# A change to a kernel

A Trainium2 kernel in raw Bass. Each change is traced through the code before it is run; then its result is given, and at the end why.

## The inputs

From the reference program:

~~~python
kernel_name = 'mk_gnn_preln_d2_gnn_r8_378f46'
~~~

The reference program's inputs, by name, type and shape:

~~~text
x: float32 [6250, 128]
src: int32 [200000]
dst: int32 [200000]
edge_attr_128: float32 [200000, 128]
L0_gnn_msg_W1: float32 [384, 128]
L0_gnn_msg_b1: float32 [128]
L0_gnn_msg_W2: float32 [128, 128]
L0_gnn_msg_b2: float32 [128]
L0_gnn_upd_W1: float32 [256, 128]
L0_gnn_upd_b1: float32 [128]
L0_gnn_upd_W2: float32 [128, 128]
L0_gnn_upd_b2: float32 [128]
L0_gnn_ln_gamma: float32 [128]
L0_gnn_ln_beta: float32 [128]
L1_gnn_W_l: float32 [128, 128]
L1_gnn_b_l: float32 [128]
L1_gnn_W_r: float32 [128, 128]
L1_gnn_b_r: float32 [128]
L1_gnn_att: float32 [4, 32]
L1_gnn_bias: float32 [128]
~~~

## The kernel

This version passes the check below. Parts that the changes do not touch are left out, as marked.

~~~python
from contextlib import ExitStack
import concourse.bass as bass
from concourse import mybir
F32 = mybir.dt.float32
BF16 = mybir.dt.bfloat16
I32 = mybir.dt.int32
I16 = mybir.dt.int16
U8 = mybir.dt.uint8
ALU = mybir.AluOpType
ACT = mybir.ActivationFunctionType
P = 128
J = 4
EG = P * J
W = 32
H = 4
U = 8
NTB = 7
# ... lines 18 to 20 left out
DEEP = 12
AHEAD = 6
# ... lines 23 to 28 stand in the diff
FRONT = 2
TINY = 1e-16
# ... lines 31 to 34 left out
def after(eng, sem, count):
    if isinstance(count, int) and count <= 0:
        return
    eng.wait_ge(sem, count)
def hold(eng, sem, count):
    if isinstance(count, int) and count <= 0:
        return
    eng.wait_ge(sem, count)
    if not isinstance(count, int):
        eng.sem_inc(GATES[str(eng.engine)], 1)
# ... lines 45 to 50 left out
        rnd = rnd - 1
# ... lines 52 to 54 left out
def rounds(eng, n_groups, body, drain):
    full, rest = n_groups // U, n_groups % U
    for rnd in range(full):
# ... lines 58 to 61 left out
        last = full if rest else full - 1
        body(last, range(rest or U, (rest or U) + drain), rest or U)
def staged(eng, n, late, body):
    first = min(n, late + 1)
# ... lines 66 to 74 left out
def gnn_program(nc, t):
    N = t["x"].shape[0]
    E = t["src"].shape[0]
    NT = -(-N // P)
    NI = -(-NT // NTB)
    NT = NI * NTB
    NP = NT * P + W
    NW = NP // W
    NR = -(-E // (EG * U))
    G = NR * U
    NBLK = -(-G // P)
    while G % NBLK:
        NBLK += 1
    GB = G // NBLK
    LAST = N - (N // P) * P
    assert N < SENTINEL and SENTINEL < 2 ** 15 and GB <= P and GB * J <= 512
    k = Kit()
    k.N, k.E, k.NT, k.NI, k.NP, k.NW = N, E, NT, NI, NP, NW
    k.NR, k.G, k.NBLK, k.GB, k.LAST = NR, G, NBLK, GB, LAST
    k.groups = -(-E // EG)
    k.tiles = -(-N // P)
    k.timely = min((k.groups - LATE - 1) // U, k.tiles)
    k.ahead = min(k.NT - 1, NR)
    assert k.groups % U == U - 1 and FRONT < LEAD <= FRONT + CH and LEAD * 3 <= 16 and NR - 1 <= NT
    assert k.tiles >= NR - 4 and NR > 4
    with ExitStack() as ctx:
        def sb(name, shape, dt):
            return ctx.enter_context(nc.sbuf_tensor(name, shape, dt))
        def sem(name):
            return ctx.enter_context(nc.semaphore(name))
        def dram(name, shape, dt):
            return nc.dram_tensor(name, shape, dt).ap()
        k.tab_a = dram("tab_a", [NP, P], F32)
        k.tab_b = dram("tab_b", [NP, P], F32)
        k.tab_b3 = dram("tab_b3", [NP + LEAD * P, 3, P], BF16)
# ... lines 110 to 117 stand in the diff
        k.acc = sb("acc", [P, 2, NP], F32)
        k.src_t = sb("src_t", [P, G + U, J], I32)
# ... lines 120 to 127 left out
        k.ident = sb("ident", [P, P], F32)
# ... lines 129 to 144 left out
        k.lone = sb("lone", [P, 2, P], F32)
# ... lines 146 to 150 left out
        k.ids = [w[0:1, :].bitcast(I32) for w in (k.wl, k.wr)]
        k.places = [w[0:1, 0:P].bitcast(I32) for w in (k.gen_base, k.gen_win_id)]
# ... lines 153 to 167 left out
        k.bias = sb("bias", [P, 1], F32)
# ... lines 169 to 172 left out
        k.bank = [ctx.enter_context(nc.psum_tensor(f"bank{i}", [P, 512], F32)) for i in range(8)]
        for eng in (nc.tensor, nc.vector, nc.scalar, nc.gpsimd, nc.sync):
            GATES[str(eng.engine)] = sem("gate_" + str(eng.engine).split(".")[-1].lower())
        with ExitStack() as live:
            sems = Sems(nc, live)
            k.both = sems.named("t_ones t_masks t_pen t_zp t_z02 t_z t_ep t_mg t_a t_turned t_at t_cd t_ndp t_gap t_drop t_s "
                                "t_acc t_tiny t_den t_rec t_v t_neg t_elu t_exp t_tp t_o t_out m_ones")
            with ExitStack() as begin:
                early = Sems(nc, begin)
                k.first = prelude_sems(early, k)
                with ExitStack() as other:
                    slow = Sems(nc, other)
                    k.slow = {"x": slow.named(X_SEMS, "x"), "b": slow.named(B_SEMS), "y": slow.named(Y_SEMS, "y")}
# ... lines 186 to 192 stand in the diff
                @block.sync
                def _(sp):
# ... lines 195 to 205 left out
                def _(pool):
# ... lines 207 to 217 left out
                def _(pe):
# ... lines 219 to 229 left out
                def _(act):
# ... lines 231 to 241 left out
                def _(dve):
# ... lines 243 to 252 left out
            sems.all += early.all + slow.all
            sems.clear()
# ... lines 255 to 259 left out
def prelude_sems(sems, k):
    s = sems.named("s_pool s_src s_dst s_conv s_acc s_wt s_zt s_tops s_tp s_tcopy s_permout s_chain s_wtc s_w2t "
                   "s_w2p s_basep s_cnt s_flagp s_flag s_w1 a_xp z_acc z_bp z_b z_st a_var a_sd a_nm a_xn a_tp "
                   "a_ht a_ap a_a a_bp a_b a_hi a_r a_mid a_lo")
    s_x = [sems.one(f"s_x{n}") for n in range(len([c for c in XCUT if c < k.NT]))]
    s_ast = [sems.one(f"a_ast{q}") for q in range(2)]
    s_bst = [sems.one(f"a_bst{q}") for q in range(2)]
    return s, s_x, s_ast, s_bst
def meet(eng, k, times):
    eng.drain().then_inc(k.s_meet, 1)
    eng.wait_ge(k.s_meet, 5 * times)
class Sems:
# ... lines 272 to 276 left out
    def named(self, names, tag=""):
        return {n: self.one(tag + n) for n in names.split()}
    def clear(self):
        with self.nc.Block() as block:
            @block.sync
            def _(sp):
                nums = sorted({one.num for one in self.all})
                first = nums[0]
                for a, b in zip(nums, nums[1:] + [None]):
                    if b != a + 1:
                        sp.sem_clear(range(first, a + 1))
                        first = b
XCUT = (0, 4, 8, 16, 24, 32, 40)
CH = 4
def prelude(nc, t, k, ctx, sems, ring, xn, at, r1, spare, stats):
    E, G, GB, NBLK, NT = k.E, k.G, k.GB, k.NBLK, k.NT
# ... lines 293 to 299 left out
    def sb(name, shape, dt=F32):
        return ctx.enter_context(nc.sbuf_tensor(name, shape, dt))
# ... lines 302 to 322 left out
    def first(c):
# ... lines 324 to 326 left out
    def tiles(c):
# ... lines 328 to 332 left out
    n_x = [16 * ((min(b, nt) > a) + (bool(k.LAST) and a <= nt < b)) for a, b in zip(cuts, cuts[1:])]
# ... lines 334 to 340 left out
    def row_loads(eng, v, name, loaded_rows):
# ... lines 342 to 347 left out
        if rest:
            b, r = full // GB, full % GB
            eng.dma_start(rows_i[r:r + 1, v, b, 0:rest],
                          t[name][full * EG:E].rearrange("(a e) -> a e", a=1)).then_inc(loaded_rows, 16)
    def col(name):
# ... lines 353 to 372 left out
    def first_sync(sp):
# ... lines 374 to 378 left out
        def load_nodes(n):
# ... lines 380 to 383 left out
            if k.LAST and a <= nt < b:
                sp.dma_start(k.X[0:k.LAST, nt, :], t["x"][nt * P:k.N, :]).then_inc(s_x[n], 16)
# ... lines 386 to 390 left out
        many = len(cuts) - 1
# ... lines 392 to 404 left out
        for c in range(1, NC):
            for dst, src in small[per * (c - 1):per * c]:
                sp.dma_start(dst, src).then_inc(s["s_wt"], 16)
# ... lines 408 to 411 left out
        for dst, src in tops:
            sp.dma_start(dst, src).then_inc(s["s_tops"], 16)
# ... lines 414 to 430 left out
    def general_rows_vector(dve):
        dve.memset(k.acc[:, :, P:], 0.0).then_inc(s["z_acc"], 1)
# ... lines 433 to 444 left out
    def first_scalar(act):
# ... lines 446 to 448 left out
        for n in range(NC + 3):
# ... lines 450 to 457 left out
            if 0 <= n - 1 < NC:
# ... lines 459 to 461 left out
                for q in range(CH - SCALED if size(c) == CH else size(c)):
                    i = c * CH + q
                    last = act.activation(xn[c % 2][:, q, :], k.X[:, i, :], ACT.Identity, scale=rs[:, i:i + 1],
                                          bias=nm[:, i:i + 1])
# ... lines 466 to 480 left out
    def first_gpsimd(pool):
# ... lines 482 to 503 left out
        pool.memset(k.acc[:, :, 0:P], 0.0).then_inc(s["s_acc"], 1)
        def scale(c):
# ... lines 506 to 531 left out
    def first_tensor(pe):
# ... lines 533 to 589 left out
        pe.transpose(p_w[:, 2 * P:3 * P], k.w2[:], k.ident[:]).then_inc(s["s_wtc"], 1)
# ... lines 591 to 596 left out
    def first_vector(dve):
# ... lines 598 to 607 left out
        dve.memset(k.X[:, k.N // P:, :], 0.0).then_inc(s["s_zt"], 1)
# ... lines 609 to 611 left out
        for n in range(steps):
            if n < NC:
                dve.wait_ge(s_x[loaded(n)], n_x[loaded(n)])
# ... lines 615 to 673 left out
            if n == 13:
# ... lines 675 to 684 left out
                dve.tensor_reduce(cnt[:, 7:8], cnt[:, 0:7], mybir.AxisListType.X, ALU.add).then_inc(s["s_cnt"], 1)
# ... lines 686 to 715 left out
def store_tables(eng, stored, rows, tables):
    for (tab, buf) in tables:
        eng.dma_start(tab[bass.ds(rows, NTB * P), :].rearrange("(t p) d -> p t d", p=P), buf).then_inc(stored, 16)
def edge_slots(ctx, nc, sems, tag, slots, marks, deep=U):
    def sb(name, shape, dt):
        return ctx.enter_context(nc.sbuf_tensor(f"{tag}_{name}", shape, dt))
    r = Kit()
    r.ring = sb("ring", [P, slots, J, P], F32)
    r.deep = deep
    r.got = [r.ring[:, u] for u in range(deep)]
    r.rows = [sb(f"rows{n}", [marks, 2, EG], I16) for n in range(U // 2)]
    r.row = [r.rows[u // 2][:, u % 2, :] for u in range(U)]
    r.win = [sb(f"win{u}", [3 * W, P], BF16) for u in range(U)]
    r.s_got = [sems.one(f"{tag}_got{u}") for u in range(deep)]
    r.s_in = [sems.one(f"{tag}_in{u}") for u in range(U)]
    return r
def window_starts(nc, eng, k, rnd, starts):
    if rnd not in starts:
        many = min(U, k.groups - rnd * U)
        _, values = nc.values_load_multi_w_load_instructions(
            k.base_i[0:1, rnd * U:rnd * U + many], engines=[eng.engine], min_val=0, max_val=k.NP - W,
            skip_runtime_bounds_check_because="base is clamped to 0 and NP - W where it is made")
        starts[rnd] = values
    return starts[rnd]
def load_rows(sp, k, r, g, u, marks):
# ... lines 741 to 748 stand in the diff
    n, i = (g + SOONER + 1) // V, (g + SOONER + 1) % V
    if i or not picked(k, n * V + V - 1):
        return
    first = U // V
    act.wait_ge(m["m_ids"], 16 * (n - first + 1))
    after(act, m["m_picked_v"], (n - 1 - first) * V)
    after(act, m["m_picked_s"], (n - 1 - first) * V)
    act.activation(k.places[n % 2], k.ids[n % 2], ACT.Copy, scale=4.0, bias=float(k.ht_at)
                   ).then_inc(m["m_places"], 1)
def pick_columns(nc, eng, k, m, g, first, many, move, done):
# ... lines 759 to 761 left out
    if i == 0:
        if n == U // V:
            eng.wait_ge(k.s_ht, k.n_ht)
        eng.wait_ge(m["m_places"], n - U // V + 1)
        after(eng, m["m_hp"], (n - 1) * V if n - 2 >= U // V else 0)
    first += i * PICKED
    _, places = nc.values_load_multi_w_load_instructions(
        k.places[n % 2][:, first:first + many], engines=[eng.engine], min_val=k.ht_at, max_val=k.ht_at + 4 * (k.N - 1),
        skip_runtime_bounds_check_because="src names rows of the node features, as the gathers take it")
    for q in range(many):
        last = move(k.lone[:, n % 2, first + q:first + q + 1].bitcast(U8),
                    k.HT[:].bitcast(U8)[:, bass.ds(places[q] - k.ht_at, 4)])
    last.then_inc(done, 1)
# ... lines 775 to 789 left out
def gather_sources(pool, k, r, s_summed, paces):
    for g in range(k.groups):
        u = g % U
        rows = -(-(k.E - g * EG) // J) if g == k.E // EG else P
        after(pool, s_summed, g - U + 1)
        for j in range(J - picked(k, g)):
# ... lines 796 to 798 left out
            pool.indirect_dma_start(out=r.got[u][0:rows, j, :], out_offset=None, in_=k.tab_a,
                                    in_offset=bass.IndirectOffsetOnAxis(ap=k.src_t[0:rows, g, j:j + 1], axis=0)
                                    ).then_inc(r.s_got[u], 16)
def gather_pairs(pool, k, r, s_turned):
    for g in range(k.groups):
# ... lines 804 to 810 stand in the diff
class General:
    def __init__(self, k, s):
        self.k, self.s = k, s
        self.groups = -(-k.E // EG)
    def each_group(self, eng, body):
        if self.groups > 1:
            with eng.Fori(0, self.groups - 1) as g:
                body(g)
        body(self.groups - 1)
    def each_window(self, eng, g, body):
        with eng.Fori(0, self.k.NW) as w:
            body(w, g * self.k.NW + w)
class Chain:
    def __init__(self, eng, sem, size, step):
        self.eng, self.sem, self.size, self.step, self.n = eng, sem, size, step, 0
    def link(self, ins):
# ... lines 827 to 829 left out
        hold(self.eng, self.sem, self.step * self.size + self.n)
    def done(self):
# ... lines 832 to 836 left out
def general_gathers(pool, ids, got, tables, s_idx, s_got, s_used, g):
    hold(pool, s_idx, 2 * (g + 1))
    for v, table in enumerate(tables):
        for j in range(J):
            pool.indirect_dma_start(out=got[v][:, j, :], out_offset=None, in_=table,
                                    in_offset=bass.IndirectOffsetOnAxis(ap=ids[:, v, j:j + 1], axis=0)
                                    ).then_inc(s_got, 16)
# ... lines 844 to 849 left out
def edges_mlp(nc, t, k, sems):
    G, NR = k.G, k.NR
    ea = t["edge_attr_128"]
    full, rest = k.E // EG, k.E % EG
    with ExitStack() as ctx:
        r = edge_slots(ctx, nc, sems, "m", 2 * U, 3 * W)
        s = sems.named("m_masks m_attrp m_attr m_hp m_sum m_h m_aggp m_agg "
# ... lines 857 to 861 left out
        def sb(name, shape, dt):
            return ctx.enter_context(nc.sbuf_tensor(name, shape, dt))
# ... lines 864 to 874 left out
        tiles = sb("n_tiles", [P, 10, P], F32)
# ... lines 876 to 879 left out
        first_sync, store_early, early_stored, first_scalar, first_gpsimd, first_tensor, first_vector = prelude(
            nc, t, k, ctx, sems, r.ring, [b[:].rearrange("p (t d) -> p t d", d=P) for b in attr_t],
# ... lines 882 to 890 left out
        k.n_tiles, k.n_stored = alone + 1, 16 * (alone + 1)
        both = slice(alone * P, k.tiles * P)
# ... lines 893 to 915 left out
        def pe_pair_summed(pe):
            pe.wait_ge(s["m_agg"], k.groups)
# ... lines 918 to 920 left out
        def pe_pair(pe):
# ... lines 922 to 938 left out
            pe.wait_ge(s["n_al"], 1)
            pe.matmul(pair_p[:, 0:2 * P], lhsT=k.att_wn[:], rhs=pair_zt, start=True, stop=True).then_inc(s["n_m"], 1)
        def act_pair(act):
            act.wait_ge(s["n_var"], alone + 1)
            act.activation(pair_sd, pair_mv[:, :, 1], ACT.Sqrt, bias=k.eps[:, 0:1]).then_inc(s["n_sd"], 1)
            act.wait_ge(s["n_var2"], alone + 1)
            act.activation(pair_sd2, pair_mv2[:, :, 1], ACT.Sqrt, bias=k.eps[:, 0:1]).then_inc(s["n_sd2"], 1)
            act.wait_ge(s["n_hp"], alone + 1)
            act.activation(pair_ht, pair_p[:, 0:2 * P], ACT.Copy).then_inc(s["n_ht"], 1)
            act.wait_ge(s["n_dt"], 1)
            act.activation(pair_zb, pair_p[:, 2 * P:4 * P], ACT.Identity, bias=k.blr[:, 0:1]).then_inc(s["n_zb"], 1)
            act.activation(k.acc[:, 0, both], pair_p[:, 0:2 * P], ACT.Identity, bias=k.bl[:, 0:1]).then_inc(s["n_al"], 1)
            act.wait_ge(s["n_rows"], alone + 2)
            act.activation(pair_r3[:, :, 0, :], pair_rows[:, :, 1, :], ACT.Copy).then_inc(s["n_hi"], 1)
            act.wait_ge(s["n_r1"], alone + 1)
            act.activation(pair_r3[:, :, 1, :], pair_r1, ACT.Copy).then_inc(s["n_mid"], 1)
            act.wait_ge(s["n_m"], alone + 1)
            act.activation(k.acc[:, 1, both], pair_p[:, 0:2 * P], ACT.Copy).then_inc(s["n_mc"], 1)
# ... lines 957 to 960 left out
        def dve_pair_summed(dve):
            dve.wait_ge(s["n_u"], alone + 1)
            dve.wait_ge(s["m_h"], k.groups)
# ... lines 964 to 967 left out
        def dve_pair(dve):
            def link(ins, done, count=alone + 1):
                ins.then_inc(s[done], 1)
                dve.wait_ge(s[done], count)
            dve.wait_ge(s["m_aggp"], k.groups)
# ... lines 973 to 1006 left out
            dve.wait_ge(s["m_hp"], k.groups)
# ... lines 1008 to 1012 left out
            dve.wait_ge(s["n_zb"], alone + 1)
# ... lines 1014 to 1019 left out
        def sp_pair(sp):
            sp.wait_ge(s["n_rows"], alone + 1)
            sp.dma_start(k.tab_l[both, :].rearrange("(t p) d -> p t d", p=P), pair_rows[:, :, 0, :]
                         ).then_inc(s["n_lout"], 16)
# ... lines 1024 to 1038 left out
        def pe_tile(pe, rnd, u):
# ... lines 1040 to 1064 left out
            if u == 6 and b is not None:
                hold(pe, s["n_h2"], b + 1)
                hold(pe, s["n_mc"], b)
                pe.transpose(p_t[:, 0:P], tile_h, k.ident[:]).then_inc(s["n_hp"], 1)
# ... lines 1069 to 1118 left out
                act.activation(tile_zb, p_t[:, P:2 * P], ACT.Identity, bias=k.blr[:, 0:1]).then_inc(s["n_zb"], 1)
# ... lines 1120 to 1165 left out
                dve.tensor_tensor(x_tile(b), x_tile(b), tile_t2, ALU.add).then_inc(s["n_x"], 1)
# ... lines 1167 to 1184 left out
            sp.dma_start(k.tab_l[cols(b), :], tile_rows[:, 0, :]).then_inc(s["n_lout"], 16)
# ... lines 1186 to 1213 left out
        ids = sb("x_ids", [P, 2, J], I32)
        got = [r.got[0], r.got[1]]
# ... lines 1216 to 1395 left out
        def fast_scalar(act):
            def rows(rnd, u, tail):
# ... lines 1398 to 1491 left out
def nodes_middle(nc, t, k, sems):
    N2 = NTB * P
    halves = [slice(0, HALF), slice(HALF, N2)]
    with ExitStack() as ctx:
        s = k.slow["b"]
        def sb(name, shape, dt=F32):
            return ctx.enter_context(nc.sbuf_tensor(name, shape, dt))
# ... lines 1499 to 1524 left out
        def both(buf, first):
# ... lines 1526 to 1528 left out
        def general_path_tensor(pe):
            def body(_, at_):
                i, _, l = at_
# ... lines 1532 to 1583 left out
        def general_path_scalar(act):
            def body(_, at_):
# ... lines 1586 to 1591 left out
                if j is not None:
                    hold(act, s["b_var"], j + 1)
                    act.activation(sd[:], mv[:, :, 1], ACT.Sqrt, bias=k.eps[:, 0:1]).then_inc(s["b_sd"], 1)
# ... lines 1595 to 1599 left out
                if j is not None:
                    hold(act, s["b_nm"], j + 1)
                    for q in range(NTB):
                        last = act.activation(yn[:, q, :], tile_of(2, q), ACT.Identity, scale=rs[:, q:q + 1],
                                              bias=nm[:, q:q + 1])
                    last.then_inc(s["b_yn"], 1)
                if l is not None:
                    hold(act, s["b_xp"], l + 1)
                    hold(act, s["b_kept"], l)
                    for b, cols in enumerate(halves):
                        last = act.activation(xrt[:, cols], k.bank[6 + b][:, 0:HALF], ACT.Identity,
                                              bias=k.br[:, 0:1])
                    last.then_inc(s["b_xr"], 1)
                    for b, cols in enumerate(halves):
                        last = act.activation(xlt[:, cols], k.bank[4 + b][:, 0:HALF], ACT.Identity,
                                              bias=k.bl[:, 0:1])
                    last.then_inc(s["b_xl"], 1)
                if j is not None:
                    hold(act, s["b_var2"], j + 1)
                    act.activation(sd2[:], mv2[:, :, 1], ACT.Sqrt, bias=k.eps[:, 0:1]).then_inc(s["b_sd2"], 1)
# ... lines 1620 to 1625 left out
                if j is not None:
                    hold(act, s["b_nm2"], j + 1)
                    hold(act, s["b_h2p"], j)
                    for q in range(NTB):
                        last = act.activation(h2[:, q, :], k.X[:, bass.ds(j * NTB + q, 1), :], ACT.Relu,
                                              scale=rs2[:, q:q + 1], bias=nm2[:, q:q + 1])
                    last.then_inc(s["b_h2"], 1)
                if l is not None:
# ... lines 1634 to 1639 left out
                    act.activation(r3[:, :, 0, :], rrow[:], ACT.Copy).then_inc(s["b_hi"], 1)
                    hold(act, s["b_r"], l + 1)
                    act.activation(r3[:, :, 1, :], r1[:], ACT.Copy).then_inc(s["b_mid"], 1)
# ... lines 1643 to 1713 left out
        def general_path_gpsimd(pool):
            with pool.Fori(0, k.NI) as l:
                hold(pool, s["b_xl"], l + 1)
                pool.tensor_copy(k.acc[:, 0, bass.ds(l * N2, N2)], xlt[:]).then_inc(s["b_kept"], 1)
# ... lines 1718 to 1735 left out
        return stage
def edges_attention(nc, t, k, sems):
# ... lines 1738 to 1744 stand in the diff
            return ctx.enter_context(nc.sbuf_tensor("t_" + name, shape, dt))
        def ring(name, n, shape, dt=F32):
            return [sb(f"{name}{q}", shape, dt) for q in range(n)]
        hot_t = ring("hot_t", 2, [P, EG], BF16)
        pen = ring("pen", 4, [P, EG])
        z02 = ring("z02", 2, [P, EG])
        zt = ring("zt", 2, [P, EG])
        logit = ring("logit", 2, [P, EG])
        a_row = ring("a_row", 2, [P, EG])
# ... lines 1754 to 1757 left out
        drop = ring("drop", 2, [P, 2, W])
# ... lines 1759 to 1761 left out
        big = sb("big", [P, 1])
        top_n = k.HT
# ... lines 1764 to 1769 stand in the diff
        tiny = sb("tiny", [P, 1])
        n_in = [16 * (2 - u % 2) for u in range(U)]
        def tile_done(b):
            return min((b + 1) * U + LATE, k.groups) if isinstance(b, int) else (b + 1) * U + LATE
        def act_den(act, b, done=0):
            after(act, s["t_acc"], done)
            after(act, s["t_rec"], b)
            act.activation(tile_den[:], k.acc[:, 1, bass.ds(b * P, P)], ACT.Identity, bias=tiny[:, 0:1]
# ... lines 1778 to 1781 left out
        def dve_v(dve, b):
            hold(dve, s["t_rec"], b + 1)
            dve.tensor_tensor(tile_v[:], k.acc[:, 0, bass.ds(b * P, P)], tile_rec[:], ALU.mult).then_inc(s["t_v"], 1)
        def dve_neg(dve, b):
            hold(dve, s["t_v"], b + 1)
            dve.tensor_scalar(tile_neg[:], tile_v[:], k.bias[:, 0:1], 0.0, ALU.add, ALU.min).then_inc(s["t_neg"], 1)
        def act_exp(act, b):
            after(act, s["t_v"], b + 1)
            after(act, s["t_elu"], b)
            act.activation(tile_pos[:], tile_v[:], ACT.Relu, bias=k.bias[:, 0:1])
# ... lines 1792 to 1797 left out
                                     op1=ALU.add).then_inc(s["t_elu"], 1)
        def pe_turn(pe, b):
# ... lines 1800 to 1811 stand in the diff
            sp.dma_start(t["out"][bass.ds(b * P, rows), :], o[0:rows, :]).then_inc(stored, 16)
        looped = max(k.NR - 4, 0)
        rest_tiles = range(looped, k.tiles)
# ... lines 1815 to 1822 left out
        y = gen.s
        y_wide = pen[1]
# ... lines 1825 to 1841 stand in the diff
                    sp.dma_start(top[h * W:(h + 1) * W, :], k.tab_es[h, :].rearrange("(w n) -> n w", n=W)
                                 ).then_inc(y["m0"], 16)
            def group(g):
                sp.dma_start(r.row[0], k.dst_rows[bass.ds(g, 1), :].to_broadcast([P, EG])).then_inc(y["in"], 16)
                hold(sp, y["acc"], (g + 1) * k.NW)
            gen.each_group(sp, group)
        def general_gpsimd(pool):
            gen.each_group(pool, lambda g: general_gathers(pool, ids, got, (k.tab_l, k.tab_r), y["idx"], y["got"],
                                                           y["group"], g))
        def general_tensor(pe):
            def group(g):
                hold(pe, y["got"], 16 * 2 * J * (g + 1))
# ... lines 1854 to 1878 left out
        def general_scalar(act):
            def group(g):
                hold(act, y["zp"], g + 1)
                act.activation(y_z02[:], p_z[0][:], ACT.Copy, scale=SLOPE).then_inc(y["z02"], 1)
                def window(w, step):
                    hold(act, y["drop"], step + 1)
                    act.activation(y_c[:], y_drop[:], ACT.Exp).then_inc(y["c"], 1)
# ... lines 1886 to 1891 left out
        def general_vector(dve):
            dve.memset(k.acc[:, 1, :], 1.0).then_inc(s["t_ones"], 1)
            dve.wait_ge(s["t_ones"], 1)
            dve.wait_ge(y["m0"], 16 * H)
            dve.tensor_scalar(top[:], top[:], -1.0, None, ALU.mult).then_inc(s["t_ones"], 1)
            dve.wait_ge(s["t_ones"], 2)
            def group(g):
# ... lines 1899 to 1903 left out
                def window(w, step):
# ... lines 1905 to 1916 left out
                    dve.tensor_tensor(y_drop[:], mold[:], prev[:], ALU.subtract).then_inc(y["drop"], 1)
# ... lines 1918 to 1931 left out
                    dve.tensor_tensor(cols, scaled[:], p_nd[0][:, 0:2 * W].rearrange("p (c w) -> p c w", c=2), ALU.add
                                      ).then_inc(y["acc"], 1)
# ... lines 1934 to 1936 left out
                dve.memset(gone[:], 0.0).then_inc(y["group"], 1)
# ... lines 1938 to 1943 left out
        def last_sync(sp):
            each_tile(sp, lambda b: sp_store(sp, b, tile_o, s["t_out"]))
            sp.wait_ge(s["t_out"], 16 * k.tiles)
        def last_tensor(pe):
            each_tile(pe, lambda b: pe_turn(pe, b))
        def last_scalar(act):
# ... lines 1950 to 1952 left out
            act.wait_ge(y["acc"], gen.groups * k.NW)
            each_tile(act, step)
        def last_vector(dve):
            def step(b):
# ... lines 1957 to 1960 left out
                dve_o(dve, b, tile_o)
            each_tile(dve, step)
        def fast_sync(sp):
            def body(rnd, slots, _):
                for u in slots:
                    g = rnd * U + u
                    hold(sp, s["t_zp"], g + 1 - U)
# ... lines 1968 to 1976 stand in the diff
            sp.wait_ge(s_end, 16 * len(rest_tiles))
        def general_path_sync(sp):
            general_sync(sp)
            last_sync(sp)
        def fast_gpsimd(pool):
            pool.wait_ge(k.m["m_sum"], k.groups)
            pool.wait_ge(k.m["n_lout"], k.n_stored)
# ... lines 1984 to 1986 left out
        def fast_tensor(pe):
            pe.wait_ge(k.m["n_mc"], k.n_tiles)
            pe.wait_ge(k.m["n_rout"], k.n_stored)
            def body(rnd, slots, tail):
                for u in slots:
                    if at := before(rnd, u, 7, tail):
                        g, q = at[0] * U + at[1], at[1]
                        hold(pe, s["t_cd"], g + 1)
                        if u == 2 and not tail and rnd >= 3:
                            pe_turn(pe, rnd - 3)
                        if tail and u == U + 2:
                            pe_turn(pe, rnd - 2)
                        hold(pe, s["t_at"], g + 1)
                        for j in range(J):
                            pe.matmul(p_nd[q % 2][:, 0:P], lhsT=r.got[g % r.deep][:, j, :], rhs=a_edge[q % 2][:, j, :],
                                      start=(j == 0), stop=(j == J - 1))
# ... lines 2003 to 2008 stand in the diff
                        pe.matmul(p_e[q % 2][:], lhsT=k.att_wn[:], rhs=zt[q % 2][:], start=True, stop=True
                                  ).then_inc(s["t_ep"], 1)
                    if at := before(rnd, u, 5, tail):
                        g, q = at[0] * U + at[1], at[1]
                        hold(pe, s["t_a"], g + 1)
                        for j in range(J):
                            e = slice(j * P, (j + 1) * P)
                            last = pe.transpose(p_turn[q % 2][:, e], a_row[q % 2][:, e], k.ident[:])
                        last.then_inc(s["t_turned"], 1)
# ... lines 2018 to 2024 stand in the diff
                            last = pe.matmul(p_z[q % 2][:, j * P:(j + 1) * P], lhsT=r.got[g % r.deep][:, j, :], rhs=k.ident[:],
                                             is_transpose=True, start=False, stop=(j == J - 1))
                        last.then_inc(s["t_zp"], 1)
            rounds(pe, k.groups, body, 9)
            for b in range(NR - 2, k.tiles):
                pe_turn(pe, b)
        def general_path_tensor(pe):
            general_tensor(pe)
# ... lines 2033 to 2038 stand in the diff
                        g, q = at[0] * U + at[1], at[1]
                        after(act, s["t_turned"], g + 1)
                        act.activation(a_edge[q % 2][:].rearrange("p j c -> p (j c)"), p_turn[q % 2][:], ACT.Copy
                                       ).then_inc(s["t_at"], 1)
                    if at := before(rnd, u, 9, tail):
                        g, q = at[0] * U + at[1], at[1]
                        after(act, s["t_drop"], g + 1)
                        act.activation(shrink[q % 2][:], drop[q % 2][:], ACT.Exp).then_inc(s["t_s"], 1)
                    if at := before(rnd, u, 3, tail):
                        g, q = at[0] * U + at[1], at[1]
                        after(act, s["t_zp"], g + 1)
                        act.activation(z02[q % 2][:], p_z[q % 2][:], ACT.Copy, scale=SLOPE
                                       ).then_inc(s["t_z02"], 1)
                    if at := before(rnd, u, 5, tail):
                        g, q = at[0] * U + at[1], at[1]
                        after(act, s["t_mg"], g + 1)
                        act.activation(a_row[q % 2][:], logit[q % 2][:], ACT.Exp, scale=-1.0,
                                       bias=den_max[q % 4][:, 1:2], accum_out=den_max[q % 4][:, 0:1]
                                       ).then_inc(s["t_a"], 1)
                    if at := before(rnd, u, 3, tail):
# ... lines 2059 to 2064 stand in the diff
                        if u == 6:
                            act_exp(act, rnd - 2)
                    if tail and u == U + 4:
                        act_den(act, rnd - 1, tile_done(rnd - 1))
            rounds(act, k.groups, body, 9)
            act_exp(act, NR - 2)
            for b in range(NR - 1, k.tiles):
                act_den(act, b, k.groups)
# ... lines 2073 to 2077 left out
        def fast_vector(dve):
            dve.wait_ge(k.m["n_mc"], k.n_tiles)
            dve.wait_ge(k.m["n_lout"], k.n_stored)
            dve.wait_ge(k.m["n_rout"], k.n_stored)
            dve.memset(tiny[:], TINY).then_inc(s["t_tiny"], 1)
            dve.memset(big[:], BIG)
            def tops(b):
                span = slice(b * P, (b + 1) * P)
                dve.tensor_copy(top_n[:, span], k.acc[:, 1, span]).then_inc(s["t_ones"], 1)
                dve.wait_ge(s["t_ones"], 2 * b + 1)
                dve.memset(k.acc[:, 1, span], 1.0).then_inc(s["t_ones"], 1)
            tops(0)
            def body(rnd, slots, tail):
                for u in slots:
                    if u == 3 and not tail and rnd + 1 < k.tiles:
# ... lines 2093 to 2098 stand in the diff
                        top_w = top_n[:, bass.ds(n0, W)]
                        after(dve, s["t_ndp"], g + 1)
# ... lines 2101 to 2104 left out
                        dve.tensor_tensor(top_w, p_nd[q % 2][:, P + W:P + 2 * W], top_w, ALU.min)
                        after(dve, s["t_gap"], 2 * g + 1)
# ... lines 2107 to 2112 stand in the diff
                            after(dve, s["t_pen"], g + 1)
                        if not before(rnd, u, 9, tail):
                            after(dve, s["t_a"], g - 1)
                        after(dve, s["t_ep"], g + 1)
                        dve.tensor_tensor_reduce(out=logit[q % 2][:], in0=p_e[q % 2][:], in1=pen[q % 4][:],
                                                 scale=1.0, scalar=3.0e38, op0=ALU.add, op1=ALU.min,
                                                 accum_out=den_max[q % 4][:, 1:2]).then_inc(s["t_mg"], 1)
                    if at := before(rnd, u, 9, tail):
                        g, q = at[0] * U + at[1], at[1]
                        n0 = window_starts(nc, dve, k, at[0], dve_starts)[q]
                        sums = k.acc[:, :, bass.ds(n0, W)]
# ... lines 2124 to 2126 left out
                        for h in range(H):
                            own = slice(h * W, (h + 1) * W)
                            dve.tensor_tensor(new[own, 0, :], p_nd[q % 2][own, own], shrink[q % 2][own, 1, :], ALU.mult)
                        dve.tensor_tensor(new[:, 1, :], p_nd[q % 2][:, P:P + W], shrink[q % 2][:, 1, :],
                                          ALU.mult).then_inc(s["t_gap"], 1)
# ... lines 2132 to 2139 stand in the diff
                        if not before(rnd, u, 9, tail):
                            after(dve, s["t_a"], g + 1)
# ... lines 2142 to 2149 left out
                    if at := before(rnd, u, 1, tail):
                        g, q = at[0] * U + at[1], at[1]
                        after(dve, r.s_in[q], n_in[q] * (at[0] + 1))
# ... lines 2153 to 2158 stand in the diff
                        dve_elu(dve, rnd - 2)
                    if not tail and rnd >= 2:
# ... lines 2161 to 2169 left out
            rounds(dve, k.groups, body, 9)
            for b in range(NR - 2, k.tiles):
# ... lines 2172 to 2178 left out
            dve.wait_ge(s["t_acc"], k.groups)
# ... lines 2180 to 2213 left out
~~~

## The check

Each version is built for the chip and then run in the instruction-level simulator with its race detector on. The run must end, and the outputs must be finite and agree with the reference within bounds. A version can fail by a data race, a semaphore race, a deadlock, NaN or inf, wrong values, a read of memory that it has not written, or a refusal by the build. The simulator fills memory that was never written with NaN and refuses most reads of bytes that still belong to an earlier tile.

## Change 1, to the kernel above

~~~diff
--- before.py
+++ after.py
@@ -23,6 +23,9 @@
 V = 4
 PICKED = P // V
 BY_VECTOR = 16
+LATE_PICKED = P // U
+LATE_BY_VECTOR = 6
+PIECE = 7
 SOONER = 2
 LEAD = 5
 SCALED = 2
@@ -110,8 +113,10 @@
         k.tab_l = dram("tab_l", [NP, P], F32)
         k.tab_r = dram("tab_r", [NP, P], F32)
         k.tab_r3 = dram("tab_r3", [NP, 3, P], BF16)
+        k.tab_x = dram("tab_x", [P, NT, P], F32)
         k.tab_es = dram("tab_es", [H, NP], F32)
         k.dst_rows = dram("dst_rows", [G, EG], I16)
+        k.x_at = -(-nc.sbuf_base // 32) * 32
         k.X = sb("X", [P, NT, P], F32)
         k.ht_at = -(-nc.sbuf_base // 32) * 32
         k.HT = sb("HT", [P, NP + LEAD * P], F32)
@@ -186,7 +191,7 @@
                     k.s_meet = slow.one("s_meet")
                 k.early = early
                 mlp = edges_mlp(nc, t, k, sems)
-            k.late = sems.named("t_end")
+            k.late = sems.named("t_end t_kept t_lt t_ids t_places t_pick_v t_pick_s t_lonep t_lone t_xl")
             middle = nodes_middle(nc, t, k, sems)
             attention = edges_attention(nc, t, k, sems)
             with nc.Block() as block:
@@ -741,8 +746,44 @@
     sp.dma_start(r.rows[u // 2][:].rearrange("p a e -> p (a e)"),
                  k.dst_rows[bass.ds(g, 2), :].rearrange("(o a) e -> o (a e)", o=1).to_broadcast([marks, 2 * EG])
                  ).then_inc(r.s_in[u], 16)
-def landed(r, g):
-    return 16 * J * (g // r.deep + 1)
+def landed(k, r, g):
+    return 16 * sum(J - late_picked(k, a) for a in range(g % r.deep, g + 1, r.deep))
+def late_picked(k, g):
+    return g % U == U - 1 and 2 * U <= g
+def late_place(act, k, s, v):
+    n, i = (v + 5) // U, (v + 5) % U
+    if i or n < 2 or not late_picked(k, n * U + U - 1) or n >= k.groups // U:
+        return
+    act.wait_ge(s["t_ids"], 16 * (n - 1))
+    after(act, s["t_pick_v"], (n - 3) * U)
+    after(act, s["t_pick_s"], (n - 3) * U)
+    act.activation(k.places[n % 2], k.ids[n % 2], ACT.Copy, scale=4.0, bias=float(k.x_at)
+                   ).then_inc(s["t_places"], 1)
+def late_pick(nc, eng, k, s, v, first, many, move, done):
+    n, i = (v + 4) // U, (v + 4) % U
+    if n < 2 or n >= k.groups // U:
+        return
+    if i == 0:
+        eng.wait_ge(s["t_places"], n - 1)
+        after(eng, s["t_lone"], n - 3)
+    first += i * LATE_PICKED
+    _, places = nc.values_load_multi_w_load_instructions(
+        k.places[n % 2][:, first:first + many], engines=[eng.engine], min_val=k.x_at, max_val=k.x_at + 4 * (k.N - 1),
+        skip_runtime_bounds_check_because="src names rows of the node features, as the gathers take it")
+    for q in range(many):
+        last = move(k.lone[:, n % 2, first + q:first + q + 1].bitcast(U8),
+                    k.X[:].rearrange("p t d -> p (t d)").bitcast(U8)[:, bass.ds(places[q] - k.x_at, 4)])
+    last.then_inc(done, 1)
+def late_fetch(sp, k, s, src, v):
+    n, i = (v + 7) // U, (v + 7) % U
+    if i or n < 2 or n >= k.groups // U:
+        return
+    g = n * U + U - 1
+    after(sp, s["t_places"], n - 3)
+    after(sp, s["t_ids"], 16 * (n - 2))
+    sp.dma_start(k.ids[n % 2].rearrange("o (p a) -> o p a", a=1),
+                 src[g * EG:(g + 1) * EG].rearrange("(o p j) -> o p j", o=1, j=J)[:, :, J - 1:J], allow_slow_non_contiguous=True
+                 ).then_inc(s["t_ids"], 16)
 def picked(k, g):
     return g % V == V - 1 and U <= g < k.groups - 1
 def placed(nc, act, k, m, g):
@@ -804,7 +845,7 @@
         u = g % r.deep
         rows = -(-(k.E - g * EG) // J) if g == k.E // EG else P
         after(pool, s_turned, g + 2 - AHEAD)
-        for j in range(J):
+        for j in range(J - late_picked(k, g)):
             pool.indirect_dma_start(out=r.got[u][0:rows, j, :], out_offset=None, in_=k.tab_l,
                                     in_offset=bass.IndirectOffsetOnAxis(ap=k.src_t[0:rows, g, j:j + 1], axis=0)
                                     ).then_inc(r.s_got[u], 16)
@@ -1738,7 +1779,7 @@
     G, NR = k.G, k.NR
     with ExitStack() as ctx:
         r = edge_slots(ctx, nc, sems, "t", DEEP, P, DEEP)
-        s = k.both
+        s = {**k.both, **k.late}
         s_end = k.late["t_end"]
         rest = range(k.tiles)[max(k.NR - 4, 0):]
         def sb(name, shape, dt=F32):
@@ -1764,6 +1805,9 @@
         p_z, p_e = k.bank[0:2], k.bank[2:4]
         p_turn, p_nd = k.bank[4:6], k.bank[6:8]
         p_out = k.bank[7][:, 2 * P:3 * P]
+        p_lone = k.bank[7][:, 3 * P:4 * P]
+        tile_x = [sb(f"tile_x{q}", [P, P]) for q in range(2)]
+        pieces = [slice(a, min(a + PIECE, k.NT)) for a in range(0, k.NT, PIECE)]
         tile_den, tile_rec, tile_v, tile_neg = (sb("tile_" + n, [P, P]) for n in ("den", "rec", "v", "neg"))
         tile_pos, tile_ex, tile_el, tile_o = (sb("tile_" + n, [P, P]) for n in ("pos", "ex", "el", "o"))
         end_o = [tile_o] + [z02[0][:, n * P:(n + 1) * P] for n in range(len(rest) - 1)]
@@ -1800,12 +1844,12 @@
             hold(pe, s["t_elu"], b + 1)
             hold(pe, s["t_o"], b)
             pe.transpose(p_out[:, 0:P], tile_el[:], k.ident[:]).then_inc(s["t_tp"], 1)
-        def dve_o(dve, b, o):
+        def dve_o(dve, b, o, kept=None):
             hold(dve, s["t_tp"], b + 1)
             if o is tile_o:
                 hold(dve, s["t_out"], 16 * b)
-            dve.tensor_tensor(o[:], p_out[:, 0:P], k.X[:, bass.ds(b, 1), :].rearrange("p a d -> p (a d)"), ALU.add
-                              ).then_inc(s["t_o"], 1)
+            mine = k.X[:, bass.ds(b, 1), :].rearrange("p a d -> p (a d)") if kept is None else kept[:]
+            dve.tensor_tensor(o[:], p_out[:, 0:P], mine, ALU.add).then_inc(s["t_o"], 1)
         def sp_store(sp, b, o, stored):
             hold(sp, s["t_o"], b + 1)
             rows = k.LAST if isinstance(b, int) and b == k.N // P else P
@@ -1825,17 +1869,17 @@
         y_hot = logit[1][:, 0:J * W].rearrange("p (j w) -> p j w", w=W)
         y_z02 = z02[0]
         y_c = sb("y_c", [P, 1])
-        y_cd = sb("y_cd", [P, W])
+        y_cd = tile_x[1][:, 0:W]
         y_mneg = sb("y_mneg", [P, H])
-        y_em = sb("y_em", [P, J, H])
+        y_em = tile_x[1][:, 2 * W:2 * W + J * H].rearrange("p (j h) -> p j h", h=H)
         y_wt = a_edge[1][:].rearrange("p j (h w) -> p j h w", w=W)
         y_wx = a_edge[0]
         p_em = k.bank[4]
         ids = sb("y_ids", [P, 2, J], I32)
         got = [r.got[0], r.got[1]]
         top = zt[1][:, 0:k.NW]
-        mg, prev, gone, mold, y_drop = (sb("y_" + n, [P, 1]) for n in ("mg", "prev", "gone", "mold", "drop"))
-        scaled = sb("y_scaled", [P, 2, W])
+        mg, prev, gone, mold, y_drop = (tile_x[0][:, 2 * W + n:2 * W + n + 1] for n in range(5))
+        scaled = tile_x[0][:, 0:2 * W].rearrange("p (c w) -> p c w", c=2)
         def general_sync(sp):
             with nc.allow_non_contiguous_dma(reason="turns the self logits, once"):
                 for h in range(H):
@@ -1968,9 +2012,24 @@
                     if u % 2 == 0:
                         hold(sp, s["t_masks"], g + 2 - U)
                     load(sp, g, u)
+                    if rnd == 0 and u < len(pieces):
+                        if u == 0:
+                            sp.wait_ge(k.m["n_x"], k.n_tiles)
+                        sp.dma_start(k.tab_x[:, pieces[u], :], k.X[:, pieces[u], :]).then_inc(s["t_kept"], 16)
+                    late_fetch(sp, k, s, t["src"], g)
+                    if u == 0 and rnd >= 3:
+                        if rnd == 3:
+                            sp.wait_ge(s["t_kept"], 16 * len(pieces))
+                        after(sp, s["t_o"], rnd - 4)
+                        after(sp, s["t_xl"], 16 * (rnd - 3))
+                        sp.dma_start(tile_x[rnd % 2][:], k.tab_x[:, rnd - 3, :]).then_inc(s["t_xl"], 16)
                     if u == 4 and not (isinstance(rnd, int) and rnd < 4):
                         sp_store(sp, rnd - 4, tile_o, s["t_out"])
             rounds(sp, k.groups, body, 0)
+            sp.wait_ge(s["t_pick_v"], U * (k.groups // U - 2))
+            sp.wait_ge(s["t_pick_s"], U * (k.groups // U - 2))
+            sp.wait_ge(s["t_xl"], 16 * (NR - 3))
+            sp.dma_start(k.X[:, NR - 3:k.tiles, :], k.tab_x[:, NR - 3:k.tiles, :]).then_inc(s["t_xl"], 16)
             for n, b in enumerate(rest_tiles):
                 sp_store(sp, b, end_o[n], s_end)
             after(sp, s["t_out"], 16 * looped)
@@ -2003,6 +2062,10 @@
                         pe.matmul(p_nd[q % 2][:, P:P + 2 * W], lhsT=k.same_head[:],
                                   rhs=cd[q % 2][:].rearrange("p a w -> p (a w)"), start=True, stop=True
                                   ).then_inc(s["t_ndp"], 1)
+                        if u == 4 and not tail and 2 <= rnd < k.groups // U:
+                            pe.wait_ge(s["t_pick_v"], U * (rnd - 1))
+                            pe.wait_ge(s["t_pick_s"], U * (rnd - 1))
+                            pe.transpose(p_lone, k.lone[:, rnd % 2, :], k.ident[:]).then_inc(s["t_lonep"], 1)
                     if at := before(rnd, u, 3, tail):
                         g, q = at[0] * U + at[1], at[1]
                         hold(pe, s["t_z"], g + 1)
@@ -2018,7 +2081,9 @@
                     if at := before(rnd, u, 1, tail):
                         g, q = at[0] * U + at[1], at[1]
                         hold(pe, s["t_masks"], g + 1)
-                        hold(pe, r.s_got[g % DEEP], landed(r, g))
+                        hold(pe, r.s_got[g % DEEP], landed(k, r, g))
+                        if late_picked(k, g):
+                            pe.wait_ge(s["t_lone"], g // U - 1)
                         pe.matmul(p_z[q % 2][:], lhsT=r.win[q][:], rhs=hot_t[q % 2][0:3 * W, :],
                                   start=True, stop=False)
                         for j in range(J):
@@ -2033,6 +2098,10 @@
             last_tensor(pe)
         def fast_scalar(act):
             act.wait_ge(s["t_tiny"], 1)
+            act.wait_ge(k.m["n_mc"], k.n_tiles)
+            act.wait_ge(k.m["n_zb"], k.n_tiles)
+            act.wait_ge(k.m["n_lout"], k.n_stored)
+            act.wait_ge(k.m["n_al"], 1)
             def body(rnd, slots, tail):
                 for u in slots:
                     if at := before(rnd, u, 7, tail):
@@ -2059,6 +2128,22 @@
                         g, q = at[0] * U + at[1], at[1]
                         act.activation(pen[q % 4][:], hot_t[q % 2][:], ACT.Identity, bias=big[:, 0:1],
                                        scale=-BIG).then_inc(s["t_pen"], 1)
+                    if rnd == 0 and 2 <= u and u - 2 < len(pieces):
+                        act.wait_ge(s["t_kept"], 16 * len(pieces))
+                        span = pieces[u - 2]
+                        act.activation(k.X[:, span, :].rearrange("p t d -> p (t d)"),
+                                       k.acc[:, 0, span.start * P:span.stop * P], ACT.Copy).then_inc(s["t_lt"], 1)
+                    if rnd == 1 and u == 0:
+                        act.wait_ge(s["t_kept"], 16 * len(pieces))
+                        span = pieces[U - 2]
+                        act.activation(k.X[:, span, :].rearrange("p t d -> p (t d)"),
+                                       k.acc[:, 0, span.start * P:span.stop * P], ACT.Copy).then_inc(s["t_lt"], 1)
+                    if not tail:
+                        if rnd == 1 and u == U // 2:
+                            act.wait_ge(s["t_lt"], len(pieces))
+                        late_place(act, k, s, rnd * U + u)
+                        late_pick(nc, act, k, s, rnd * U + u, LATE_BY_VECTOR, LATE_PICKED - LATE_BY_VECTOR,
+                                  lambda out, col: act.activation(out, col, ACT.Copy), s["t_pick_s"])
                     if not tail and rnd >= 2:
                         if u == 4:
                             act_den(act, rnd - 2, tile_done(rnd - 2))
@@ -2093,6 +2178,8 @@
                         tops(rnd + 1)
                     if u == 5 and not tail and rnd + 1 < k.tiles:
                         dve.wait_ge(s["t_ones"], 2 * (rnd + 2))
+                    if rnd == 1 and u == 1 and not tail:
+                        dve.wait_ge(s["t_lt"], len(pieces))
                     if at := before(rnd, u, 9, tail):
                         g, q = at[0] * U + at[1], at[1]
                         n0 = window_starts(nc, dve, k, at[0], dve_starts)[q]
@@ -2107,6 +2194,10 @@
                         dve.tensor_scalar(drop[q % 2][:, 0, :], gap[:], 0.0, None, ALU.min)
                         dve.tensor_scalar(drop[q % 2][:, 1, :], gap[:], -1.0, 0.0, ALU.mult, ALU.min
                                           ).then_inc(s["t_drop"], 1)
+                        if u == U - 2 and not tail and 2 <= rnd < k.groups // U:
+                            dve.wait_ge(s["t_lonep"], rnd - 1)
+                            dve.tensor_copy(r.got[(rnd * U + U - 1) % DEEP][:, J - 1, :], p_lone
+                                            ).then_inc(s["t_lone"], 1)
                     if at := before(rnd, u, 5, tail):
                         g, q = at[0] * U + at[1], at[1]
                         if not before(rnd, u, 3, tail):
@@ -2132,8 +2223,10 @@
                         after(dve, s["t_gap"], 2 * g + 2)
                         dve.tensor_tensor(sums, old[:], new[:], ALU.add).then_inc(s["t_acc"], 1)
                     if u == 4 and not tail and rnd >= 3:
-                        dve_o(dve, rnd - 3, tile_o)
+                        dve.wait_ge(s["t_xl"], 16 * (rnd - 2))
+                        dve_o(dve, rnd - 3, tile_o, tile_x[rnd % 2])
                     if tail and u == U + 4:
+                        dve.wait_ge(s["t_xl"], 16 * (NR - 2))
                         dve_o(dve, rnd - 2, end_o[rnd - 2 - looped])
                     if at := before(rnd, u, 7, tail):
                         g, q = at[0] * U + at[1], at[1]
@@ -2153,6 +2246,8 @@
                         after(dve, s["t_pen"], g - 1)
                         dve.tensor_scalar(hot_t[q % 2][:], r.row[q], k.win_id[:, bass.ds(g, 1)], None,
                                           ALU.is_equal).then_inc(s["t_masks"], 1)
+                    if not tail:
+                        late_pick(nc, dve, k, s, rnd * U + u, 0, LATE_BY_VECTOR, dve.tensor_copy, s["t_pick_v"])
                     if u == 0 and not tail and rnd >= 3:
                         dve_elu(dve, rnd - 3)
                     if tail and u == U:
~~~

### Trace

1. The hunks in order.
- Constants: `LATE_PICKED` = 16, `LATE_BY_VECTOR` = 6, `PIECE` = 7.
- New DRAM `tab_x`, address `x_at`, ten more `k.late` semaphores.
- `landed` counts by sum; `late_picked`, `late_place`, `late_pick`, `late_fetch` use `k.ids`, `k.places`, `k.lone`, `k.X`.
- `gather_pairs` drops column J-1 of late groups.
- `s` merges `k.late`; `p_lone` is bank 7 columns 384:512; `tile_x` has two buffers; `pieces` is formed.
- `dve_o` takes `kept`; most of the general path's small buffers become views of `tile_x`.
- SP saves X, fetches ids, reloads tiles, and restores the end of X.
- PE transposes `lone` and waits `t_lone`.
- ACT copies `acc[:, 0]` into X and picks columns.
- DVE waits `t_lt`, copies `p_lone` into the gather ring, reads `tile_x`, and picks.

2. Which groups are late? `g % U == U - 1 and 2 * U <= g` gives 23, 31, and so on. `groups % U == U - 1`, so with F = groups//U = NR-1 the last is 8(F-1)+7. The helpers take n from 2 to F-1, hence groups 8n+7: the same set. `landed` for g=23 (slot 11) sums group 11 (4) and group 23 (3): 16*7 = 112. The pool issues 4 and 3 gathers there. Closed.

3. Ids and places. `late_fetch` fires at v = 8(n-1)+1: 9 for n=2. It waits `t_places` n-3, which is the place made for n-2, the earlier reader of `ids[n % 2]`, and all prior fetches at 16*(n-2). `late_place` fires at v=11 with `t_ids` at 16. Its wait for (n-3)*8 picks covers n-2. The slice is 128 words for a `[1, 128]` row. Closed.

4. Picks. For n=2, v runs 12 to 19; i*16 plus 0..5 on DVE and 6..15 on ACT fill 128 columns. Slot `lone[n % 2]` waits `t_lone` n-3, the copy for n-2. The PE wait U*(rnd-1) is 8 at rnd=2, reached at u=3, before PE's u=4 transpose. The value is a uint8 copy of four bytes at 4*src in X. Engines and memories are legal. Closed.

5. X as the column table. SP saves seven pieces (NT of at least 43 is implied by `pieces[U - 2]`; NT is a multiple of 7, 49 for N = 6250). ACT waits `t_kept` 16*7 before overwriting X. Pieces 0..5 go at u=2..7 of round 0, piece 6 at round 1 u=0. DVE waits `t_lt` 7 at round 1 u=1, before the first stage-9 update of `acc` (item 0). Does that cycle? ACT at round 1 u=0 needs `t_turned` 2, `t_zp` 6 and `t_mg` 4, all of which come from DVE no later than round 1 u=0. No cycle. ACT waits `t_lt` 7 at round 1 u=4 before picking. Who last writes `acc[:, 0]` for the unpaired tiles is among lines left out; the pair's write is covered by `n_al`.

6. Residual tiles. Round 3 loads tile 0 into `tile_x[1]`; DVE waits 16*(rnd-2) = 16. Reuse at round 5 waits `t_o` 1, the read of tile 0. The loop makes NR-3 loads; the restore raises `t_xl` to 16*(NR-2), which the tail waits before `dve_o` of tile NR-3 from X. The restore first waits all 8(F-2) picks on both engines. It does not depend on the tail's output, so no hang.

7. Gather ring. DVE writes `r.got[(8*rnd+7) % 12][:, 3, :]` at u=6, after `t_ndp` for item 8*rnd-3. The old occupant is 8*rnd-5, already consumed by that count. PE reads the late group at the next round's u=0, after `t_lone` rnd-1. Closed for these bytes.

8. The bank of `p_lone`. At u=4 PE's stage-7 item is 8*rnd-3, q=5, so `p_nd[q % 2]` is bank 7. The order is: the `same_head` matmul with `.then_inc(s["t_ndp"], 1)`, then the two pick waits, then `pe.transpose(p_lone, ...)`, also bank 7, all 128 partitions. Does DVE's read of `p_nd[1]` wait for that transpose?

9. DVE handles item 8*rnd-3 at u=6: `after(dve, s["t_ndp"], g + 1)`, then `dve.tensor_tensor(top_w, p_nd[q % 2][:, P + W:P + 2 * W], top_w, ALU.min)`. `dve.wait_ge(s["t_lonep"], rnd - 1)` comes only after this, at the end of the block. `t_ndp` was raised before the transpose and does not cover it.

10. Can another wait cover it? Before that read, DVE's u=5 stage 5 waits `t_ep` for item 8*rnd, which PE makes at u=3. `t_z02` for item 8*rnd+2 rests on `t_zp` from PE's u=3. The ACT results used likewise stem from PE work no later than u=3 on the printed lines. So nothing printed orders the u=4 transpose before the u=6 read. The Trainium skill (PSUM page) says a TensorE write and a VectorE read on the same bank and quadrant collide even at disjoint columns, and that guarding goes by bank.

11. Comparison: `pe_turn` also writes bank 7 (`p_out`), but at u=2 before the `t_ndp` matmul, and PE matmuls complete in program order, so `t_ndp` covers it. DVE's u=4 reads of bank 7 precede its stage-7 block, where `cd` appears to be made; PE's `t_cd` wait then puts its writes after them. The new transpose is the one bank access outside this discipline. In time, PE usually reaches the transpose while DVE is still in u=4 or u=5, so an actual overlap is not certain; the bytes are disjoint too.

12. Remaining places. The general path's views in `tile_x` do not overlap (0:64 and 64:69; 0:32 and 64:80). Space growth is about half a KiB, and its total cannot be formed.

13. Weighing: counts, wraps and the X round trip close. The one fault found is the unordered same-bank pair, TensorE transpose into bank 7 against DVE's `p_nd[1]` read. It is a fault if the detector orders by bank, harmless if it goes by bytes or by actual overlap. The forecast leans to a PSUM bank conflict, met first at round 2, with a pass the close alternative.

Verdict before the run: it fails with a data race (chance of passing: 47 in 100).

### Result

The version failed with a data race.

~~~text
PsumBankConflict: PSUM bank conflict (core 0): DVE READ(bank7) and the earlier PE WRITE(bank7) both use PSUM bank 7, partitions 0-31, and nothing orders them: the earlier instruction is PE instruction #7615 and engine DVE is only synchronized with PE instructions through #7614.
Prior Instruction I-30400 :  PE Matmult wait:S[t_pick_s]>=8 out=[dt.float32@bank7_set+384:[[512, 128], [1, 128]]] in=[dt.float32@ident_set:[[128, 128], [1, 128]], dt.float32@lone_set:[[256, 128], [1, 128]]] start_tensor_calc=True stop_tensor_calc=True is_transpose=True tile_size=(128, 128) tile_position=(0, 0)  update:S[t_lonep]++1
Current Instruction I-105946 : DVE TensorTensor out=[dt.float32@t_gap_set:[[32, 128], [1, 32]]] in=[dt.float32@bank7_set+160:[[512, 128], [1, 32]], dt.float32@HT_set:R[DVE_tmp_105949][[6944, 128], [1, 32]]] op=AluOpType.subtract  update:S[t_gap]++1
~~~

## Why change 1 failed

Another version passed the same check. Against the failing version:

~~~diff
--- before.py
+++ after.py
@@ -2055,6 +2055,10 @@
                             pe_turn(pe, rnd - 3)
                         if tail and u == U + 2:
                             pe_turn(pe, rnd - 2)
+                        if u == 4 and not tail and 2 <= rnd < k.groups // U:
+                            pe.wait_ge(s["t_pick_v"], U * (rnd - 1))
+                            pe.wait_ge(s["t_pick_s"], U * (rnd - 1))
+                            pe.transpose(p_lone, k.lone[:, rnd % 2, :], k.ident[:]).then_inc(s["t_lonep"], 1)
                         hold(pe, s["t_at"], g + 1)
                         for j in range(J):
                             pe.matmul(p_nd[q % 2][:, 0:P], lhsT=r.got[g % r.deep][:, j, :], rhs=a_edge[q % 2][:, j, :],
@@ -2062,10 +2066,6 @@
                         pe.matmul(p_nd[q % 2][:, P:P + 2 * W], lhsT=k.same_head[:],
                                   rhs=cd[q % 2][:].rearrange("p a w -> p (a w)"), start=True, stop=True
                                   ).then_inc(s["t_ndp"], 1)
-                        if u == 4 and not tail and 2 <= rnd < k.groups // U:
-                            pe.wait_ge(s["t_pick_v"], U * (rnd - 1))
-                            pe.wait_ge(s["t_pick_s"], U * (rnd - 1))
-                            pe.transpose(p_lone, k.lone[:, rnd % 2, :], k.ident[:]).then_inc(s["t_lonep"], 1)
                     if at := before(rnd, u, 3, tail):
                         g, q = at[0] * U + at[1], at[1]
                         hold(pe, s["t_z"], g + 1)
~~~

At `u == 4` PE handles item 8·rnd−3, q = 5, so `p_nd[q % 2]` is bank 7. The `same_head` matmul raises `t_ndp`, and only afterwards does `pe.transpose(p_lone, ...)` write bank 7 from column 384.

DVE reaches that item at `u == 6`. It waits only `after(dve, s["t_ndp"], g + 1)` and then reads columns 160 to 191 of bank 7, the `subtract` into `t_gap`. `t_lonep` is awaited later in the block. This matches the message: DVE is synchronized through #7614, the transpose is #7615, and `wait:S[t_pick_s]>=8` equals U·(rnd−1) at rnd = 2.

The deciding rule comes from the skill's PSUM page: two engines on one bank × quadrant must be ordered, disjoint columns included.

The repair puts the two waits and the transpose ahead of the item's matmuls. PE matmuls complete in program order, so the `t_ndp` increment now also covers the transpose. That cures the ordering for this pair.

A chip would be exposed too: if the accesses overlap in time, the skill gives `PSUM_COLLISION`, status 1004, and mostly wrong read data. Whether they overlap in time was not run.

The trace in hindsight. Steps 8 to 10 decided it, with the right bank, item and missing wait. Step 9 quoted the `ALU.min` read; the message names the `subtract` that precedes it, which stands in left-out lines behind the same wait.

Step 5 is false in "all of which come from DVE": `t_turned` and `t_zp` are incremented by PE, only `t_mg` by DVE.

Step 11 guessed where `cd` is made, from left-out lines.

Step 1 miscounts the semaphores: `k.late` now names ten, and since `t_end` was there before, nine are added.

The result settles step 13's doubt: the detector orders by bank, not bytes, and the pair is met at round 2. The printed `HT` stride 6944 = 49·128 + 32 + 640 confirms NT = 49, hence seven pieces. The repaired version's pass agrees with the remaining closures.

To carry over. When a PE write is added to a PSUM bank that another engine reads, check whether it is issued before or after the matmul whose semaphore that reader waits on, even when the columns are disjoint.
